# Patch embedding, time mixing, expert mixture, two-layer LSTM and quantized feed-forward

A Trainium2 kernel in raw Bass, and a series of changes to it. Each change is traced through the code, then its result is given.

Five engine programs run side by side and are ordered by counting semaphores. Four chunks of input are convolved, pooled, projected and normalized into eight row tiles, and then pass through time mixing and an expert mixture in two groups. A two-layer LSTM follows for 16 steps: the tensor engine forms gate sums, the scalar engine applies exponentials and tanh, and the vector engine updates the cells and writes the hidden states into the two-slot buffers `hs0` and `hs1`. Gpsimd zeroes those buffers early and copies each layer 1 state from `hs1` into `yt`, counting the zeroing of `hs1` and the copies on `y_copied`, while `l_h[1]` counts the layer 1 states. A feed-forward stage with block-scaled fp4 rounding then writes eight result tiles through the two slots of `res`, which the sync engine stores to `out`.

## The inputs

The reference program's inputs, by name, type and shape:

~~~text
x: float32 [64, 256, 256]
L0_tok_conv_w: float32 [256, 256, 16]
L0_tok_conv_b: float32 [256]
L0_tok_proj_w: float32 [256, 768]
L0_tok_proj_b: float32 [256]
L0_tok_ln_g: float32 [256]
L0_tok_ln_b: float32 [256]
L0_tok_pos_table: float32 [4096, 256]
L0_attn_time_decay: float32 [256]
L0_attn_time_first: float32 [256]
L0_attn_time_mix_k: float32 [256]
L0_attn_time_mix_v: float32 [256]
L0_attn_time_mix_r: float32 [256]
L0_attn_Wk: float32 [256, 256]
L0_attn_Wv: float32 [256, 256]
L0_attn_Wr: float32 [256, 256]
L0_attn_Wo: float32 [256, 256]
L0_ffn_gate_w: float32 [256, 8]
L0_ffn_gate_b: float32 [8]
L0_ffn_expert_w: float32 [8, 256, 256]
L0_ffn_expert_b: float32 [8, 256]
L1_attn_w_ih_0: float32 [1024, 256]
L1_attn_w_hh_0: float32 [1024, 256]
L1_attn_b_0: float32 [1024]
L1_attn_w_ih_1: float32 [1024, 256]
L1_attn_w_hh_1: float32 [1024, 256]
L1_attn_b_1: float32 [1024]
L1_attn_proj_w: float32 [256, 256]
L1_attn_proj_b: float32 [256]
L1_attn_ln_g: float32 [256]
L1_attn_ln_b: float32 [256]
L1_ffn_w_gate: float32 [704, 256]
L1_ffn_w_up: float32 [704, 256]
L1_ffn_w_down: float32 [256, 704]
~~~

## The kernel

This version passes the check below. Parts that the changes do not touch are left out, as marked.

~~~python
from contextlib import ExitStack
import concourse.bass as bass
from concourse import mybir
F32 = mybir.dt.float32
I32 = mybir.dt.int32
ALU = mybir.AluOpType
ACT = mybir.ActivationFunctionType
AX_X = mybir.AxisListType.X
P = 128
SEQ, T, D = 64, 16, 256
BS = 16
ROWS = SEQ * T
TILES = ROWS // P
DC = D // P
CH = 4
CR = ROWS // CH
CT = CR // P
KQ = 4
G = 2
GR = ROWS // G
GT = GR // P
GS = SEQ // G
TP = T + 1
E = 8
H4 = 4 * D // P
INNER = 704
HALF = INNER // 2
IC = (INNER + P - 1) // P
GU = 2 * INNER // P
BLK = 16
EPS = 1e-5
RSQRT_SEED = float(0x5F3759DF)
STICKY = 1.0 - 2.0 ** -23
MAGIC = 2.0 ** 22
def program(nc, a, out):
    with ExitStack() as ctx:
        def sb(name, shape, dt=F32):
            return ctx.enter_context(nc.sbuf_tensor(name, shape, dt))
        def sem(name):
            return ctx.enter_context(nc.semaphore(name))
# ... lines 41 to 55 left out
        er = arena[:, 20864:21888].rearrange("p (c r) -> p c r", c=DC)
        gx = arena[:, 12416:20608].rearrange("p (t m b) -> p t m b", t=T, m=H4)
        experts = arena[:, 21888:25984].rearrange("p (c e d) -> p c e d", c=DC, e=E)
        wgu_t = arena[:, 25984:28800].rearrange("p (c i) -> p c i", c=DC)
        xtp = sb("xtp", [P, DC, SEQ, TP])
        xt = sb("xt", [P, DC, ROWS])
        comb = sb("comb", [P, 2, 6, CR])
        mean = sb("mean", [P, 2, DC * CR])
        ss = sb("ss", [P, 2, DC, CR])
        projw = sb("projw", [P, 6, D])
        attw = sb("attw", [P, 4, DC, D])
        lprojw = sb("lprojw", [P, DC, D])
        gatew = sb("gatew", [P, DC, E])
        expb = sb("expb", [E, D])
        wd_t = sb("wd_t", [P, IC, D])
        ewm = sb("ewm", [P, DC, GS * TP])
        h = sb("h", [P, TILES, D])
        xn = sb("xn", [P, TILES, D])
        ident = sb("ident", [P, P])
        rows = sb("rows", [P, 6, D])
        pos = sb("pos", [P, D])
        gateb = sb("gateb", [P, E])
        cols = sb("cols", [P, 6, DC])
        ewu = sb("ewu", [P, 2, DC])
        lbias0 = sb("lbias0", [P, H4])
        lbias1 = sb("lbias1", [P, H4])
        bst = sb("bst", [P, TILES, 6])
        mv = sb("mv", [P, TILES, 2])
        rs = sb("rs", [P, 4, TILES])
        lg = sb("lg", [P, 3, GT, E])
        lgs = sb("lgs", [P, 3, GT])
        wT = sb("wT", [E, GR])
        ones8 = sb("ones8", [P, 1])
        hs0 = sb("hs0", [P, 2, DC, SEQ])
        hs1 = sb("hs1", [P, 2, DC, SEQ])
        cst = sb("cst", [P, 2, DC * SEQ])
        ff = arena[:, 21888:24704].rearrange("p (a i) -> p a i", a=4)
        gat = ff[:, 0:2, 0:512]
        act = ff[:, 2:4, 0:512]
        ltmp = arena[:, 24704:25728].rearrange("p (l a b) -> p l a b", l=2, a=4)
        bsc = sb("bsc", [P, 2, 192])
        ps = ctx.enter_context(nc.psum_tensor("ps", [P, 8, 512], F32))
        yt = comb[:, :, :, :].rearrange("p a b c -> p (a b c)")[:, 0:2048].rearrange("p (c s t) -> p c s t", c=DC, s=SEQ)
        hqt = comb[:, :, :, :].rearrange("p a b c -> p (a b c)")[:, 2048:2048 + IC * P].rearrange("p (c r) -> p c r", c=IC)
        res = mean[:, :, :]
        xflat = xtp[:, :, :, :].rearrange("p c s t -> p (c s t)")
        xtp4 = xflat[:, 0:2048].rearrange("p (j d) -> p j d", j=TILES)
        x_in = [[sem(f"x_in{s}_{q}") for q in range(KQ)] for s in range(2)]
        convw_in = [sem(f"convw_in{q}") for q in range(KQ)]
        small_in = sem("small_in")
        attw_in = sem("attw_in")
        experts_in = sem("experts_in")
        ffw_in = sem("ffw_in")
        lstm_in = sem("lstm_in")
        out_done = [sem("out_done0"), sem("out_done1")]
        ident_made = sem("ident_made")
        conv_ready = sem("conv_ready")
        conv_used = sem("conv_used")
        mean_ready = sem("mean_ready")
        max_ready = sem("max_ready")
        dev_ready = sem("dev_ready")
        sq_ready = sem("sq_ready")
        ss_ready = sem("ss_ready")
        std_ready = sem("std_ready")
        proj_ready = sem("proj_ready")
        proj_read = sem("proj_read")
        affine_in = sem("affine_in")
        affine_out = sem("affine_out")
        xn1_ready = sem("xn1_ready")
        xt1_turned = sem("xt1_turned")
        xtp_ready = sem("xtp_ready")
        pads_made = sem("pads_made")
        decay_exp = sem("decay_exp")
        mix_ready = sem("mix_ready")
        kvr_ready = sem("kvr_ready")
        exp_ready = sem("exp_ready")
        ekv_ready = sem("ekv_ready")
        rw_ready = sem("rw_ready")
        wo_ready = sem("wo_ready")
        xn2_ready = sem("xn2_ready")
        xt2_turned = sem("xt2_turned")
        xt2_ready = sem("xt2_ready")
        logits_ready = sem("logits_ready")
        logits_max = sem("logits_max")
        logits_exp = sem("logits_exp")
        gates_ready = sem("gates_ready")
        gates_turned = sem("gates_turned")
        wT_ready = sem("wT_ready")
        expert_ready = sem("expert_ready")
        expert_used = sem("expert_used")
        ebias_ready = sem("ebias_ready")
        xn3_ready = sem("xn3_ready")
        xt3_turned = sem("xt3_turned")
        xt3_ready = sem("xt3_ready")
        gx_sum = sem("gx_sum")
        gx_ready = sem("gx_ready")
        wq_scale = sem("wq_scale")
        wq_unit = sem("wq_unit")
        wq_magic = sem("wq_magic")
        wq_ready = sem("wq_ready")
        wq_turned = sem("wq_turned")
        wqt_ready = sem("wqt_ready")
        state_zero = sem("state_zero")
        l_sum = [sem("l0_sum"), sem("l1_sum")]
        l_pre = [sem("l0_pre"), sem("l1_pre")]
        l_act = [sem("l0_act"), sem("l1_act")]
        l_cell = [sem("l0_cell"), sem("l1_cell")]
        cell_part = [sem("l0_cell_part"), sem("l1_cell_part")]
        l_tanh = [sem("l0_tanh"), sem("l1_tanh")]
        l_h = [sem("l0_h"), sem("l1_h")]
        y_copied = sem("y_copied")
        lp_ready = sem("lp_ready")
        lp_bias = sem("lp_bias")
        gelu_ready = sem("gelu_ready")
        aff5_in = sem("aff5_in")
        aff5_out = sem("aff5_out")
        xq_ready = sem("xq_ready")
        xqt_turned = sem("xqt_turned")
        xqt_ready = sem("xqt_ready")
        gu_ready = sem("gu_ready")
        silu_ready = sem("silu_ready")
        gu_used = sem("gu_used")
        hq_ready = sem("hq_ready")
        hqt_turned = sem("hqt_turned")
        hqt_ready = sem("hqt_ready")
        down_ready = sem("down_ready")
        res_ready = sem("res_ready")
        dve_chain = sem("dve_chain")
        pool_chain = sem("pool_chain")
        act_chain = sem("act_chain")
        def bc(ap, shape):
            return ap.to_broadcast(shape)
        block = ctx.enter_context(nc.Block())
        @block.sync
        def _(sp):
            n = 0
            for q in range(KQ):
                sp.dma_start(convw[:, q * 4:q * 4 + 4], a["convw"][:, q * 4:q * 4 + 4]).then_inc(convw_in[q], 16)
                sp.dma_start(xin[:, 0, q * 4:q * 4 + 4], a["x"][0, q]).then_inc(x_in[0][q], 16)
            for q in range(KQ):
                sp.dma_start(xin[:, 1, q * 4:q * 4 + 4], a["x"][1, q]).then_inc(x_in[1][q], 16)
            sp.dma_start(attw[:], a["attw"]).then_inc(attw_in, 16)
            for c in range(2, CH):
                for q in range(KQ):
                    if q == 0:
                        sp.wait_ge(conv_ready, c - 1)
                        sp.wait_ge(max_ready, c - 1)
                        sp.wait_ge(dev_ready, 4 * (c - 1))
                    sp.dma_start(xin[:, c % 2, q * 4:q * 4 + 4], a["x"][c, q]).then_inc(x_in[c % 2][q], 16)
            sp.wait_ge(conv_ready, CH)
            sp.wait_ge(max_ready, CH)
            sp.wait_ge(dev_ready, 4 * CH)
            sp.wait_ge(ss_ready, 4 * CH)
            sp.dma_start(experts, a["experts"]).then_inc(experts_in, 16)
            sp.dma_start(w_gu, a["w_gu"]).then_inc(ffw_in, 16)
            sp.dma_start(w_dn, a["w_dn"]).then_inc(ffw_in, 16)
            sp.dma_start(lstm_w, a["lstm_w"]).then_inc(lstm_in, 16)
            for j in range(TILES):
                sp.wait_ge(res_ready, j + 1)
                sp.dma_start(out[j], res[:, j % 2, 0:D]).then_inc(out_done[j % 2], 16)
            for s in range(2):
                sp.wait_ge(out_done[s], 8 * TILES)
        @block.gpsimd
        def _(pool):
            count = [0]
            def link(ins):
                count[0] += 1
                ins.then_inc(pool_chain, 1)
                pool.wait_ge(pool_chain, count[0])
            link(pool.memset(ident[:], 0.0))
            pool.affine_select(out=ident[:], in_=ident[:], compare_op=ALU.not_equal, fill=1.0, base=0,
                               pattern=[[-1, P]], channel_multiplier=1).then_inc(ident_made, 1)
            pool.memset(xtp[:, :, :, 0:1], 0.0).then_inc(pads_made, 1)
            pool.memset(hs0[:], 0.0).then_inc(state_zero, 1)
            pool.memset(hs1[:], 0.0).then_inc(y_copied, 1)
            pool.memset(cst[:], 0.0).then_inc(state_zero, 1)
            pool.wait_ge(small_in, NSMALL * 16)
            link(pool.tensor_tensor(pos[:], pos[:], rows[:, 2, :], ALU.add))
            for c in range(CH + 1):
                if c < CH:
                    for u in range(4):
                        n = 4 * c + u
                        cc, r0 = u // 2, (u % 2) * P
                        if u == 0:
                            pool.wait_ge(mean_ready, c + 1)
                        if n >= 2:
                            pool.wait_ge(ss_ready, n - 1)
                        pool.tensor_tensor(
                            dev[:, n % 2], xin[:, c % 2, :, cc, r0:r0 + P],
                            bc(mean[:, c % 2, cc * CR + r0:cc * CR + r0 + P].unsqueeze(1), [P, BS, P]),
                            ALU.subtract).then_inc(dev_ready, 1)
                if c >= 1:
                    for j in range(2 * (c - 1), 2 * c):
                        pool.wait_ge(affine_in, j + 1)
                        link(pool.tensor_tensor(h[:, j], h[:, j], rows[:, 1, :], ALU.mult))
                        pool.tensor_tensor(h[:, j], h[:, j], pos[:], ALU.add).then_inc(affine_out, 1)
            pool.wait_ge(ss_ready, 4 * CH)
            pool.wait_ge(conv_ready, CH)
            ekz = ek[:, :, :].rearrange("p c (s t) -> p c s t", t=TP)
            ekvz = ekv[:, :, :].rearrange("p c (s t) -> p c s t", t=TP)
            pool.wait_ge(max_ready, CH)
            pool.memset(ekz[:, :, :, 0:1], 0.0).then_inc(pads_made, 1)
            pool.memset(ekvz[:, :, :, 0:1], 0.0).then_inc(pads_made, 1)
            for t in range(T):
                pool.wait_ge(l_h[1], t + 1)
                pool.tensor_copy(yt[:, :, :, t], hs1[:, t % 2]).then_inc(y_copied, 1)
            for j in range(TILES):
                pool.wait_ge(aff5_in, j + 1)
                link(pool.tensor_tensor(xn[:, j], xn[:, j], rows[:, 4, :], ALU.mult))
                link(pool.tensor_tensor(xn[:, j], xn[:, j], rows[:, 5, :], ALU.add))
                pool.tensor_tensor(h[:, j], h[:, j], xn[:, j], ALU.add).then_inc(aff5_out, 1)
        @block.scalar
        def _(act_e):
            e = act_e
            NS = [0]
            def small(dst, src):
                NS[0] += 1
                e.dma_start(dst, src).then_inc(small_in, 16)
            small(cols[:], a["cols"])
            small(projw[:], a["projw"])
            for i, name in enumerate(["tok_proj_b", "tok_ln_g", "tok_ln_b", "l_proj_b", "l_ln_g", "l_ln_b"]):
                small(rows[:, i, :], a[name].to_broadcast([P, D]))
            for s in range(P // T):
                small(pos[s * T:(s + 1) * T, :], a["pos"])
            small(gateb[:], a["gate_b"].to_broadcast([P, E]))
            small(gatew[:], a["gate_w"])
            small(expb[:], a["expert_b"])
            small(lbias0[:], a["l_b0"])
            small(lbias1[:], a["l_b1"])
            small(lprojw[:], a["lprojw"])
            assert NS[0] == NSMALL
            e.wait_ge(small_in, NSMALL * 16)
            def finish_chunk(c):
                if c >= 2:
                    e.wait_ge(proj_ready, c - 1)
                e.wait_ge(conv_ready, c + 1)
                for o in range(DC):
                    e.activation(comb[:, c % 2, o], ps[:, 2 * (c % 2) + o, 0:CR], ACT.Identity,
                                 bias=cols[:, 0, o:o + 1]).then_inc(conv_used, 1)
                e.wait_ge(ss_ready, 4 * c + 4)
                e.activation(comb[:, c % 2, 2:4], ss[:, c % 2], ACT.Sqrt, scale=1.0 / (BS - 1)).then_inc(std_ready, 1)
            def evacuate_xtp(c):
                e.wait_ge(xt1_turned, c + 1)
                if c == 0:
                    e.wait_ge(pads_made, 1)
                for cc in range(DC):
                    ins = e.activation(xtp[:, cc, c * 16:(c + 1) * 16, 1:TP],
                                 ps[:, 5 + c % 2, cc * CR:(cc + 1) * CR].rearrange("p (s t) -> p s t", s=16),
                                 ACT.Identity)
                ins.then_inc(xtp_ready, 1)
            for c in range(CH):
                for u in range(4):
                    n = 4 * c + u
                    e.wait_ge(dev_ready, n + 1)
                    e.activation(dev[:, n % 2], dev[:, n % 2], ACT.Square).then_inc(sq_ready, 1)
                finish_chunk(c)
                if c >= 1:
                    evacuate_xtp(c - 1)
            evacuate_xtp(CH - 1)
# ... lines 315 to 362 left out
            def lstm_act(l, n):
                e.wait_ge(l_pre[l], n)
                G_, A_ = gat[:, l], act[:, l]
                e.activation(A_[:, 0:256], G_[:, 0:256], ACT.Exp).then_inc(l_act[l], 1)
                e.activation(A_[:, 256:384], G_[:, 256:384], ACT.Tanh).then_inc(l_act[l], 1)
                e.activation(A_[:, 384:512], G_[:, 384:512], ACT.Tanh, scale=0.5).then_inc(l_act[l], 1)
            def lstm_tanh(l, n):
                e.wait_ge(l_cell[l], n)
                e.activation(ltmp[:, l, 3, :], cst[:, l], ACT.Tanh).then_inc(l_tanh[l], 1)
# ... lines 372 to 379 left out
            lstm_tanh(1, T)
            for j in range(TILES):
                e.wait_ge(lp_bias, j + 1)
                e.activation(xtp4[:, j], xtp4[:, j], ACT.Gelu).then_inc(gelu_ready, 1)
            for i in range(TILES // 2):
                e.wait_ge(xqt_turned, i + 1)
                e.activation(xt[:, :, 2 * i * P:(2 * i + 2) * P], ps[:, 4 + i].rearrange("p (c r) -> p c r", c=DC),
                             ACT.Identity).then_inc(xqt_ready, 1)
            for j in range(TILES):
                for hf in range(2):
                    n = 2 * j + hf
# ... lines 391 to 402 left out
        def _(e):
            count = [0]
            def link(ins):
                count[0] += 1
                ins.then_inc(dve_chain, 1)
                e.wait_ge(dve_chain, count[0])
            def stats(src, j):
                link(e.bn_stats(bst[:, j], src))
                return e.bn_aggr(mv[:, j], bst[:, j])
            def rsqrt(j0, n):
                v, y, t = rs[:, 0, j0:j0 + n], rs[:, 1, j0:j0 + n], rs[:, 2, j0:j0 + n]
                link(e.tensor_scalar(v, mv[:, j0:j0 + n, 1], EPS, None, ALU.add))
                link(e.tensor_scalar(t.bitcast(I32), v.bitcast(I32), 1, None, ALU.logical_shift_right))
                link(e.tensor_scalar(y.bitcast(I32), t.bitcast(I32), -1.0, RSQRT_SEED, ALU.mult, ALU.add))
                for _ in range(3):
                    link(e.tensor_tensor(t, y, y, ALU.mult))
                    link(e.scalar_tensor_tensor(t, t, -0.5, v, ALU.mult, ALU.mult))
                    link(e.scalar_tensor_tensor(y, t, 1.5, y, ALU.add, ALU.mult))
            def normalize(dst, src, j):
                return e.tensor_scalar(dst, src, mv[:, j, 0:1], rs[:, 1, j:j + 1], ALU.subtract, ALU.mult)
            def layernorm(dst, src, j0, n, done):
                for j in range(j0, j0 + n):
                    link(stats(src(j), j))
                rsqrt(j0, n)
                for j in range(j0, j0 + n):
                    normalize(dst(j), src(j), j).then_inc(done, 1)
            def tok(c):
                e.wait_ge(proj_ready, c + 1)
                for i in range(2):
                    j = 2 * c + i
                    ins = e.tensor_tensor(h[:, j], ps[:, 4, i * D:(i + 1) * D], rows[:, 0, :], ALU.add)
                    if i == 0:
                        link(ins)
                    else:
                        ins.then_inc(proj_read, 1)
                e.wait_ge(proj_read, c + 1)
                layernorm(lambda j: h[:, j], lambda j: h[:, j], 2 * c, 2, affine_in)
            def tok2(c):
                e.wait_ge(affine_out, 2 * c + 2)
                layernorm(lambda j: xn[:, j], lambda j: h[:, j], 2 * c, 2, xn1_ready)
# ... lines 443 to 472 left out
            def mixes(g):
                e.wait_ge(xtp_ready, 2 * g + 2)
                if g:
                    e.wait_ge(kvr_ready, 3 * g)
                for cc in range(DC):
                    x1 = xtp[:, cc, g * GS:(g + 1) * GS, 1:TP]
                    x0 = xtp[:, cc, g * GS:(g + 1) * GS, 0:T]
                    d = sa[:, cc, 0:GR].rearrange("p (s t) -> p s t", t=T)
                    link(e.tensor_tensor(d, x1, x0, ALU.subtract))
                    for i, m in enumerate((xk, xv, xr)):
                        e.scalar_tensor_tensor(m[:, cc].rearrange("p (s t) -> p s t", t=T), d,
                                               cols[:, 3 + i, cc:cc + 1], x0, ALU.mult, ALU.add).then_inc(mix_ready, 1)
# ... lines 485 to 506 left out
                    def cur(b):
                        return b[:, cc].rearrange("p (s t) -> p s t", t=TP)[:, :, 1:TP]
                    def before(b):
                        return b[:, cc].rearrange("p (s t) -> p s t", t=TP)[:, :, 0:T]
                    def flat(b):
                        return b[:, cc].rearrange("p (s t) -> p s t", t=T)
# ... lines 513 to 522 left out
            def after_wo(g):
                e.wait_ge(wo_ready, g + 1)
                for j in range(GT * g, GT * g + GT):
                    i = j - GT * g
                    link(e.tensor_tensor(h[:, j], h[:, j], ps[:, 6 + i // 2, (i % 2) * D:(i % 2 + 1) * D], ALU.add))
                layernorm(lambda j: xn[:, j], lambda j: h[:, j], GT * g, GT, xn2_ready)
# ... lines 529 to 570 left out
            def fp4(x, n, tmp, s, ready):
                nb = n // BLK
                xb = x.rearrange("p (b k) -> p b k", k=BLK)
                tb = tmp.rearrange("p (b k) -> p b k", k=BLK)
                scale, inv = bsc[:, s, 0:nb], bsc[:, s, nb:2 * nb]
                link(e.tensor_reduce(scale, xb, AX_X, ALU.max, apply_absolute_value=True))
                link(e.tensor_scalar(scale, scale, 1.0 / 6.0, 1e-12, ALU.mult, ALU.max))
                link(e.reciprocal(inv, scale))
                link(e.tensor_scalar(inv, inv, STICKY, None, ALU.mult))
                link(e.tensor_tensor(xb, xb, bc(inv.unsqueeze(2), [P, nb, BLK]), ALU.mult))
                link(e.tensor_scalar(tmp.bitcast(I32), x.bitcast(I32), 0x7F800000, 0x00400000,
                                     ALU.bitwise_and, ALU.bitwise_or))
                link(e.tensor_scalar(tmp, tmp, 1.5, MAGIC, ALU.max, ALU.mult))
                link(e.tensor_tensor(x, x, tmp, ALU.add))
                link(e.tensor_tensor(x, x, tmp, ALU.subtract))
                e.tensor_tensor(xb, xb, bc(scale.unsqueeze(2), [P, nb, BLK]), ALU.mult).then_inc(ready, 1)
            mixes(0)
            wkv(0)
            mixes(1)
            after_wo(0)
            wkv(1)
            moe(0)
            after_wo(1)
            moe(1)
            e.wait_ge(ffw_in, 32)
            e.wait_ge(wo_ready, G)
            for j, n in ((0, 6), (6, 5)):
                fp4(w_gu[:, j:j + n].rearrange("p j k -> p (j k)"), n * D, xflat[:, 0:n * D], 0, wq_ready)
                e.wait_ge(wq_ready, 1 if j == 0 else 2)
            fp4(w_dn.rearrange("p c i -> p (c i)"), DC * INNER, xflat[:, 0:DC * INNER], 0, wq_ready)
            e.wait_ge(wq_ready, 3)
            e.wait_ge(state_zero, 2)
            e.wait_ge(y_copied, 1)
            def lstm_pre(l, n, t):
                if l == 0:
                    add = gx[:, bass.ds(t, 1)].rearrange("p a m b -> p (a m) b")
                else:
                    add = bc(lbias1[:].unsqueeze(2), [P, H4, SEQ])
                e.wait_ge(l_sum[l], n)
                e.tensor_tensor(gat[:, l].rearrange("p (m b) -> p m b", m=H4),
                                ps[:, l].rearrange("p (m b) -> p m b", m=H4), add, ALU.add).then_inc(l_pre[l], 1)
            def lstm_cell(l, n, slot):
                ei, ef, tg, to = (act[:, l, 128 * i:128 * (i + 1)] for i in range(4))
                e.wait_ge(l_act[l], n * 3 - 2)
                e.tensor_tensor(ltmp[:, l, 0], ef, cst[:, l], ALU.mult).then_inc(cell_part[l], 1)
                e.wait_ge(l_act[l], n * 3 - 1)
                e.tensor_tensor(ltmp[:, l, 1], ei, tg, ALU.mult).then_inc(cell_part[l], 1)
                e.wait_ge(cell_part[l], n * 3 - 1)
                e.tensor_tensor(cst[:, l], ltmp[:, l, 0], ltmp[:, l, 1], ALU.add).then_inc(l_cell[l], 1)
                e.wait_ge(l_act[l], n * 3)
                e.tensor_scalar(ltmp[:, l, 2], act[:, l, 384:512], 0.5, 0.5, ALU.mult, ALU.add).then_inc(cell_part[l], 1)
                e.wait_ge(l_tanh[l], n)
                e.wait_ge(cell_part[l], n * 3)
                if l == 1:
                    e.wait_ge(y_copied, n - 1)
                e.tensor_tensor((hs0, hs1)[l][:, slot].rearrange("p c b -> p (c b)"), ltmp[:, l, 2], ltmp[:, l, 3],
                                ALU.mult).then_inc(l_h[l], 1)
            e.wait_ge(gx_ready, 2 * H4)
            lstm_pre(0, 1, 0)
            lstm_cell(0, 1, 0)
            with e.Fori(1, T - 1, 2) as t:
                for k in range(2):
                    lstm_pre(0, t + (k + 1), t + k)
                    lstm_cell(0, t + (k + 1), (1 + k) % 2)
                    lstm_pre(1, t + k, None)
                    lstm_cell(1, t + k, k % 2)
            lstm_pre(0, T, T - 1)
            lstm_cell(0, T, 1)
            for n in (T - 1, T):
                lstm_pre(1, n, None)
                lstm_cell(1, n, (n - 1) % 2)
            for j in range(TILES):
                e.wait_ge(lp_ready, j // 2 + 1)
                e.tensor_tensor(xtp4[:, j], ps[:, 2 + j // 2, (j % 2) * D:(j % 2 + 1) * D], rows[:, 3, :],
                                ALU.add).then_inc(lp_bias, 1)
            for g in range(G):
                for j in range(GT * g, GT * g + GT):
                    e.wait_ge(gelu_ready, j + 1)
                    link(e.tensor_tensor(xn[:, j], xn[:, j], xtp4[:, j], ALU.add))
                layernorm(lambda j: xn[:, j], lambda j: xn[:, j], GT * g, GT, aff5_in)
            def last_norm(g):
                e.wait_ge(aff5_out, GT * g + GT)
                for j in range(GT * g, GT * g + GT):
                    link(stats(h[:, j], j))
                rsqrt(GT * g, GT)
                for j in range(GT * g, GT * g + GT):
                    link(normalize(xn[:, j], h[:, j], j))
                    fp4(xn[:, j], D, ff[:, 0, 0:D], j % 2, xq_ready)
                e.wait_ge(xq_ready, GT * g + GT)
            last_norm(0)
            last_norm(1)
            for j in range(TILES):
                for hf in range(2):
                    n = 2 * j + hf
                    e.wait_ge(silu_ready, n + 1)
                    if hf == 0 and j:
                        e.wait_ge(hqt_turned, j)
                    x = ff[:, 0, hf * HALF:(hf + 1) * HALF]
                    e.tensor_tensor(x, ff[:, 3, hf * HALF:(hf + 1) * HALF], ps[:, 2 * (n % 2) + 1, 0:HALF],
                                    ALU.mult).then_inc(gu_used, 1)
                    e.wait_ge(gu_used, n + 1)
                    fp4(x, HALF, ff[:, 1, 0:HALF], hf, hq_ready)
                    e.wait_ge(hq_ready, n + 1)
                e.wait_ge(down_ready, j + 1)
                if j >= 2:
                    e.wait_ge(out_done[j % 2], 16 * (j // 2))
                e.tensor_tensor(res[:, j % 2, 0:D], h[:, j], ps[:, 6 + j % 2, 0:D], ALU.add).then_inc(res_ready, 1)
        @block.tensor
        def _(e):
            def chain(dst, pairs):
                for i, (w, x) in enumerate(pairs):
                    ins = e.matmul(dst, w, x, start=(i == 0), stop=(i == len(pairs) - 1))
                return ins
            def tok(c):
                if c == 0:
                    e.wait_ge(small_in, NSMALL * 16)
                else:
                    e.wait_ge(proj_read, c)
                e.wait_ge(conv_used, 2 * c + 2)
                e.wait_ge(max_ready, c + 1)
                e.wait_ge(std_ready, c + 1)
                for i in range(2):
                    ins = chain(ps[:, 4, i * D:(i + 1) * D],
                                [(comb[:, c % 2, k, i * P:(i + 1) * P], projw[:, k]) for k in range(6)])
                ins.then_inc(proj_ready, 1)
            def turn(c):
                if c == 0:
                    e.wait_ge(ident_made, 1)
                e.wait_ge(xn1_ready, 2 * c + 2)
                if c >= 2:
                    e.wait_ge(xtp_ready, c - 1)
                for cc in range(DC):
                    for i in range(2):
                        ins = e.transpose(ps[:, 5 + c % 2, cc * CR + i * P:cc * CR + (i + 1) * P],
                                          xn[:, 2 * c + i, cc * P:(cc + 1) * P], ident[:])
                ins.then_inc(xt1_turned, 1)
            for c in range(CH):
                if c >= 2:
                    e.wait_ge(conv_used, 2 * (c - 1))
                for k in range(BS):
                    if k % 4 == 0:
                        e.wait_ge(x_in[c % 2][k // 4], 16 * (c // 2 + 1))
                        if c == 0:
                            e.wait_ge(convw_in[k // 4], 16)
                    for cc in range(DC):
                        for o in range(DC):
                            ins = e.matmul(ps[:, 2 * (c % 2) + o, 0:CR], convw[:, k, cc, o * P:(o + 1) * P],
                                           xin[:, c % 2, k, cc], start=(k == 0 and cc == 0),
                                           stop=(k == BS - 1 and cc == DC - 1))
                    if k == 5 and c >= 1:
                        tok(c - 1)
                ins.then_inc(conv_ready, 1)
                if c >= 1:
                    turn(c - 1)
            tok(CH - 1)
            turn(CH - 1)
            def kvr(g):
                if g == 0:
                    e.wait_ge(attw_in, 16)
                    e.wait_ge(conv_used, 2 * CH)
# ... lines 731 to 740 left out
            def wo(g):
                e.wait_ge(rw_ready, g + 1)
                for i in range(GT):
                    ins = chain(ps[:, 6 + i // 2, (i % 2) * D:(i % 2 + 1) * D],
                                [(rw[:, cc, i * P:(i + 1) * P], attw[:, 3, cc]) for cc in range(DC)])
                ins.then_inc(wo_ready, 1)
            def turn_group(g, done):
                for cc in range(DC):
                    for i in range(GT):
                        ins = e.transpose(ps[:, 6 + cc, i * P:(i + 1) * P],
                                          xn[:, GT * g + i, cc * P:(cc + 1) * P], ident[:])
                ins.then_inc(done, 1)
# ... lines 753 to 787 left out
            wo(0)
            moe(0)
            e.wait_ge(xn3_ready, GT)
            wo(1)
            moe(1)
            for g in range(G):
                e.wait_ge(xn3_ready, GT * (g + 1) if g else TILES)
                if g:
                    e.wait_ge(xt3_ready, g)
                turn_group(g, xt3_turned)
            e.wait_ge(xt3_ready, G)
            e.wait_ge(lstm_in, 16)
            for n in range(2 * H4):
                m, hf = n % H4, n // H4
                if n >= 4:
                    e.wait_ge(gx_ready, n - 3)
                chain(ps[:, n % 4], [(lstm_w[:, 0, cc, m * P:(m + 1) * P], xt[:, cc, hf * GR:(hf + 1) * GR])
                                     for cc in range(DC)]).then_inc(gx_sum, 1)
            e.wait_ge(wq_ready, 3)
            for n in range(3):
                if n:
                    e.wait_ge(wqt_ready, n)
                for cc in range(DC):
                    for i in range(min(4, GU - 4 * n)):
                        ins = e.transpose(ps[:, 4 + cc, i * P:(i + 1) * P], w_gu[:, 4 * n + i, cc * P:(cc + 1) * P], ident[:])
                ins.then_inc(wq_turned, 1)
            e.wait_ge(wqt_ready, 3)
            for i in range(3):
                for k in range(2):
                    ic = 2 * i + k
                    w = min(P, INNER - ic * P)
                    for c in range(DC):
                        ins = e.transpose(ps[0:w, 4 + i, k * D + c * P:k * D + (c + 1) * P],
                                          w_dn[:, c, ic * P:ic * P + w], ident[:])
                ins.then_inc(wq_turned, 1)
            def gates(l, hprev0, hprev1):
                for m in range(H4):
                    cs = slice(m * P, (m + 1) * P)
                    if l == 0:
                        pairs = [(lstm_w[:, 1, cc, cs], hprev0[:, cc]) for cc in range(DC)]
                    else:
                        pairs = [(lstm_w[:, 3, cc, cs], hprev1[:, cc]) for cc in range(DC)]
                        pairs += [(lstm_w[:, 2, cc, cs], hprev0[:, cc]) for cc in range(DC)]
                    ins = chain(ps[:, l, m * SEQ:(m + 1) * SEQ], pairs)
                ins.then_inc(l_sum[l], 1)
            e.wait_ge(gx_ready, 2 * H4)
            e.wait_ge(state_zero, 2)
            e.wait_ge(y_copied, 1)
            gates(0, hs0[:, 1], None)
            def layer0(t, slot):
                e.wait_ge(l_h[0], t)
                gates(0, hs0[:, slot], None)
            def layer1(t, slot):
                e.wait_ge(l_h[0], t + 1)
                e.wait_ge(l_h[1], t)
                gates(1, hs0[:, slot], hs1[:, 1 - slot])
            with e.Fori(1, T - 1, 2) as t:
                layer0(t, 0)
                layer1(t - 1, 0)
                layer0(t + 1, 1)
                layer1(t, 1)
            layer0(T - 1, 0)
            layer1(T - 2, 0)
            layer1(T - 1, 1)
            e.wait_ge(y_copied, T + 1)
            for j in range(TILES):
                ins = chain(ps[:, 2 + j // 2, (j % 2) * D:(j % 2 + 1) * D],
                            [(yt[:, cc, 8 * j:8 * j + 8, :].rearrange("p s t -> p (s t)"), lprojw[:, cc])
                             for cc in range(DC)])
                if j % 2:
                    ins.then_inc(lp_ready, 1)
            for i in range(TILES // 2):
                e.wait_ge(xq_ready, 2 * i + 2)
                for cc in range(DC):
                    for k in range(2):
                        ins = e.transpose(ps[:, 4 + i, cc * D + k * P:cc * D + (k + 1) * P],
                                          xn[:, 2 * i + k, cc * P:(cc + 1) * P], ident[:])
                ins.then_inc(xqt_turned, 1)
            e.wait_ge(wqt_ready, 7)
            def gate_up(j):
                if j % 2 == 0:
                    e.wait_ge(xqt_ready, j // 2 + 1)
                for hf in range(2):
                    n = 2 * j + hf
                    if n >= 2:
                        e.wait_ge(gu_used, n - 1)
                    for k in range(2):
                        ins = chain(ps[:, 2 * (n % 2) + k, 0:HALF],
                                    [(xt[:, cc, j * P:(j + 1) * P],
                                      wgu_t[:, cc, k * INNER + hf * HALF:k * INNER + (hf + 1) * HALF])
                                     for cc in range(DC)])
                    ins.then_inc(gu_ready, 1)
            gate_up(0)
            for j in range(TILES):
                if j + 1 < TILES:
                    gate_up(j + 1)
                e.wait_ge(hq_ready, 2 * j + 2)
                if j == 0:
                    e.wait_ge(xqt_ready, TILES // 2)
                else:
                    e.wait_ge(hqt_ready, 3 * j)
                for ic in range(IC):
                    w = min(P, INNER - ic * P)
                    ins = e.transpose(ps[0:w, 4 + ic // 4, (ic % 4) * P:(ic % 4 + 1) * P],
                                      ff[:, 0, ic * P:ic * P + w], ident[:])
                ins.then_inc(hqt_turned, 1)
                e.wait_ge(hqt_ready, 3 * j + 3)
                if j >= 2:
                    e.wait_ge(res_ready, j - 1)
                pairs = [(hqt[0:min(P, INNER - ic * P), ic], wd_t[0:min(P, INNER - ic * P), ic]) for ic in range(IC)]
                chain(ps[:, 6 + j % 2, 0:D], pairs).then_inc(down_ready, 1)
NSMALL = 22
def kernel(**inputs):
# ... lines 901 to 904 left out
    def halves(w):
        return w.reshape(w.shape[0] // P, P, w.shape[1]).transpose(1, 0, 2)
    def column(v):
        return v.reshape(-1, P).T
# ... lines 909 to 937 left out
    aps = {k: nc.dram_tensor("in_" + k, v.shape, mybir.dt.from_np(v.dtype), kind="ExternalInput").ap() for k, v in arrays.items()}
    out = nc.dram_tensor("out", (TILES, P, D), F32, kind="ExternalOutput").ap()
# ... lines 940 to 943 left out
~~~

## The check

Each version is built for the chip and then run in the instruction-level simulator with its race detector on. The run must end, and the outputs must be finite and agree with the reference within bounds. A version can fail by a data race (a PSUM bank conflict among them), a semaphore race, a deadlock, NaN or inf, wrong values, a read of memory that it has not written, or a refusal by the build. The simulator fills memory that was never written with NaN and refuses most reads of bytes that still belong to an earlier tile.

## Change 1, to the kernel above

~~~diff
--- before.py
+++ after.py
@@ -622,7 +622,7 @@
                 e.wait_ge(l_tanh[l], n)
                 e.wait_ge(cell_part[l], n * 3)
                 if l == 1:
-                    e.wait_ge(y_copied, n - 1)
+                    e.wait_ge(y_copied, n)
                 e.tensor_tensor((hs0, hs1)[l][:, slot].rearrange("p c b -> p (c b)"), ltmp[:, l, 2], ltmp[:, l, 3],
                                 ALU.mult).then_inc(l_h[l], 1)
             e.wait_ge(gx_ready, 2 * H4)
~~~

In `lstm_cell`, the layer 1 wait on `y_copied` before the write to `hs1` rises from `n - 1` to `n`. Two things are to be checked: whether the copy that brings `y_copied` to `n` needs only `l_h[1]` increments that the vector engine makes before this wait, and whether every earlier read of the `hs1` slot is finished when step `n` overwrites it.

`pool.memset(hs1[:], 0.0).then_inc(y_copied, 1)` brings `y_copied` to 1, and copy `t` brings it to `t + 2`. The value `n` is therefore reached by copy `n - 2`, which waits for `l_h[1]` at `n - 1`. Layer 1 cell `n - 1` makes that increment, and the vector program issues it before cell `n`. For `n = 1` the memset is enough; for `n = 16` copy 14 needs `l_h[1]` at 15. Nothing the copy needs stands behind the wait, so no circle closes.

Cell `n` writes slot `(n - 1) % 2`. Gpsimd last reads that slot in copy `n - 3`, and `y_copied` at `n` covers copies 0 to `n - 2`. The tensor engine reads it in the gates of `layer1(n - 2, ...)`. `lstm_pre(1, n, ...)` has already waited for `l_sum[1]` at `n`, which the gates of `layer1(n - 1, ...)` make, and the Trainium skill's page "TensorE: Matmul & The Clock Gate" has matmuls complete in program order. Both readers are finished when the slot is overwritten.

Verdict: it passes the check.

Result: the version passed the check.

## Change 2, to the kernel above

~~~diff
--- before.py
+++ after.py
@@ -107,7 +107,7 @@
         experts_in = sem("experts_in")
         ffw_in = sem("ffw_in")
         lstm_in = sem("lstm_in")
-        out_done = [sem("out_done0"), sem("out_done1")]
+        out_done = sem("out_done")
         ident_made = sem("ident_made")
         conv_ready = sem("conv_ready")
         conv_used = sem("conv_used")
@@ -212,9 +212,8 @@
             sp.dma_start(lstm_w, a["lstm_w"]).then_inc(lstm_in, 16)
             for j in range(TILES):
                 sp.wait_ge(res_ready, j + 1)
-                sp.dma_start(out[j], res[:, j % 2, 0:D]).then_inc(out_done[j % 2], 16)
-            for s in range(2):
-                sp.wait_ge(out_done[s], 8 * TILES)
+                sp.dma_start(out[j], res[:, j % 2, 0:D]).then_inc(out_done, 16)
+            sp.wait_ge(out_done, 16 * TILES)
         @block.gpsimd
         def _(pool):
             count = [0]
@@ -673,7 +672,7 @@
                     e.wait_ge(hq_ready, n + 1)
                 e.wait_ge(down_ready, j + 1)
                 if j >= 2:
-                    e.wait_ge(out_done[j % 2], 16 * (j // 2))
+                    e.wait_ge(out_done, 16 * (j - 1))
                 e.tensor_tensor(res[:, j % 2, 0:D], h[:, j], ps[:, 6 + j % 2, 0:D], ALU.add).then_inc(res_ready, 1)
         @block.tensor
         def _(e):
~~~

The two semaphores of `out_done` become one, which all the output stores increment, and the waits before a `res` write and at the end are recounted. Two things are to be checked: whether the final wait for `16 * TILES` covers every store, and whether `out_done` at `16 * (j - 1)` implies that store `j - 2` has finished reading `res[:, j % 2]`.

The sync engine issues `TILES` = 8 stores, and each adds 16 to `out_done`, 128 in all. `sp.wait_ge(out_done, 16 * TILES)` asks for 128, so every increment of every store must have arrived. The final wait covers all stores.

At `j = 2` the vector engine waits for `out_done` at 16 and then overwrites `res[:, 0, 0:D]`, which store 0 reads. Store 0 is issued after `res_ready` reaches 1 and store 1 after it reaches 2. The vector engine makes both increments without any wait on `out_done`, and the sync engine waits for nothing between the two stores except `res_ready`. Both stores can be in flight, with 32 increments on their way to one semaphore.

The Trainium skill's page "DMA: Bandwidth & Descriptors" states that a transfer's engines finish independently and that a later transfer can fill the count of an earlier one. The 16 can come partly from store 1, so store 0 may still be reading slot 0 when tile 2 is written there.

Verdict: it fails with a semaphore race.

Result: the version failed with a semaphore race.

~~~text
SemaphoreRace: DVE (I-2220) waits for semaphore $117 out_done >= 16, which can be met by SP (I-88) (incremented it to 16) and also by SP (I-90) (incremented it to 32): on hardware the wait may pass after either.
~~~

## Change 3, on top of change 1

~~~diff
--- before.py
+++ after.py
@@ -227,7 +227,8 @@
                                pattern=[[-1, P]], channel_multiplier=1).then_inc(ident_made, 1)
             pool.memset(xtp[:, :, :, 0:1], 0.0).then_inc(pads_made, 1)
             pool.memset(hs0[:], 0.0).then_inc(state_zero, 1)
-            pool.memset(hs1[:], 0.0).then_inc(y_copied, 1)
+            pool.memset(hs1[:, 0], 0.0).then_inc(y_copied, 1)
+            pool.memset(hs1[:, 1], 0.0).then_inc(l_h[1], 1)
             pool.memset(cst[:], 0.0).then_inc(state_zero, 1)
             pool.wait_ge(small_in, NSMALL * 16)
             link(pool.tensor_tensor(pos[:], pos[:], rows[:, 2, :], ALU.add))
@@ -839,7 +840,7 @@
                 gates(0, hs0[:, slot], None)
             def layer1(t, slot):
                 e.wait_ge(l_h[0], t + 1)
-                e.wait_ge(l_h[1], t)
+                e.wait_ge(l_h[1], t + 1)
                 gates(1, hs0[:, slot], hs1[:, 1 - slot])
             with e.Fori(1, T - 1, 2) as t:
                 layer0(t, 0)
~~~

The memset of `hs1` is split by slot, with slot 1 counted on `l_h[1]` instead of `y_copied`, and the `l_h[1]` wait in `layer1` rises by one. Two things are to be checked: whether the wait in `layer1` covers both the memset and the preceding cell's write, and whether gpsimd's `l_h[1]` wait implies that `hs1[:, t % 2]` holds step `t`'s output before the copy into `yt`.

The memset of `hs1[:, 1]` brings `l_h[1]` to 1, and layer 1 cell `n` then brings it to `n + 1`. `layer1(0, 0)` waits for 1 and reads slot 1. Cell 1 cannot supply that count, because it follows `lstm_pre(1, ...)`, which waits for the `l_sum[1]` increment of these same gates. `layer1(t, slot)` waits for `t + 1`, the count of cell `t`, whose slot it reads. This wait covers the memset and the preceding cell.

Gpsimd still has `pool.wait_ge(l_h[1], t + 1)`. At `t = 0` it asks for 1, which gpsimd's own memset supplies. Copy 0 reads `hs1[:, 0]`, but the cell that writes step 0 there brings `l_h[1]` to 2.

That cell has `n = 1` and waits for `y_copied` at 1, which the memset of slot 0 gives; copy 0 brings it only to 2. Nothing orders copy 0's read against cell 1's write of the same slot, and the copy can carry zeros into `yt`. Every later `t` is short by the same one count.

Verdict: it fails with a data race.

Result: the version failed with a data race.

~~~text
RaceCondition: Single-core race (core 0)
WRITE(hs1) without proper synchronization with prior op READ(hs1) which is Pool instruction #48, but this WRITE is only synchronized with Pool instructions through #47.
Prior Instruction I-192 :  PL TensorCopy wait:S[l1_h]>=1 out=[dt.float32@comb_set:[[3072, 128], [16, 128]]] in=[dt.float32@hs1_set:[[256, 128], [1, 128]]]  update:S[y_copied]++1
Current Instruction I-1607 : DVE TensorTensor wait:S[y_copied]>=R[DVE_DVE___fori_1554_i_snap_1557] out=[dt.float32@hs1_set:[[256, 128], [1, 128]]] in=[dt.float32@arena_set+25472:[[28800, 128], [1, 128]], dt.float32@arena_set+25600:[[28800, 128], [1, 128]]] op=AluOpType.mult  update:S[l1_h]++1
~~~

## Change 4, on top of change 1

This one passes the check and is taken as given; later changes start from it.

~~~diff
--- before.py
+++ after.py
@@ -227,7 +227,8 @@
                                pattern=[[-1, P]], channel_multiplier=1).then_inc(ident_made, 1)
             pool.memset(xtp[:, :, :, 0:1], 0.0).then_inc(pads_made, 1)
             pool.memset(hs0[:], 0.0).then_inc(state_zero, 1)
-            pool.memset(hs1[:], 0.0).then_inc(y_copied, 1)
+            pool.memset(hs1[:, 0], 0.0).then_inc(y_copied, 1)
+            pool.memset(hs1[:, 1], 0.0).then_inc(l_h[1], 1)
             pool.memset(cst[:], 0.0).then_inc(state_zero, 1)
             pool.wait_ge(small_in, NSMALL * 16)
             link(pool.tensor_tensor(pos[:], pos[:], rows[:, 2, :], ALU.add))
@@ -257,7 +258,7 @@
             pool.memset(ekz[:, :, :, 0:1], 0.0).then_inc(pads_made, 1)
             pool.memset(ekvz[:, :, :, 0:1], 0.0).then_inc(pads_made, 1)
             for t in range(T):
-                pool.wait_ge(l_h[1], t + 1)
+                pool.wait_ge(l_h[1], t + 2)
                 pool.tensor_copy(yt[:, :, :, t], hs1[:, t % 2]).then_inc(y_copied, 1)
             for j in range(TILES):
                 pool.wait_ge(aff5_in, j + 1)
@@ -839,7 +840,7 @@
                 gates(0, hs0[:, slot], None)
             def layer1(t, slot):
                 e.wait_ge(l_h[0], t + 1)
-                e.wait_ge(l_h[1], t)
+                e.wait_ge(l_h[1], t + 1)
                 gates(1, hs0[:, slot], hs1[:, 1 - slot])
             with e.Fori(1, T - 1, 2) as t:
                 layer0(t, 0)
~~~

## Change 5, on top of change 4

~~~diff
--- before.py
+++ after.py
@@ -623,7 +623,7 @@
                 e.wait_ge(l_tanh[l], n)
                 e.wait_ge(cell_part[l], n * 3)
                 if l == 1:
-                    e.wait_ge(y_copied, n)
+                    e.wait_ge(y_copied, n - 1)
                 e.tensor_tensor((hs0, hs1)[l][:, slot].rearrange("p c b -> p (c b)"), ltmp[:, l, 2], ltmp[:, l, 3],
                                 ALU.mult).then_inc(l_h[l], 1)
             e.wait_ge(gx_ready, 2 * H4)
~~~

In `lstm_cell`, the layer 1 wait on `y_copied` before the write to `hs1` goes from `n` back to `n - 1`. Two things are to be checked: whether the first cell write to `hs1[:, 1]` is ordered after the memset of that slot, and whether `y_copied` at `n - 1` covers the last copy out of the slot that step `n` overwrites.

Cell 2 is the first to write `hs1[:, 1]`, and its wait is now for `y_copied` at 1, which the memset of slot 0 alone satisfies. The memset of slot 1 increments `l_h[1]`. `layer1(0, 0)` waits for `l_h[1]` at 1 before the gates that increment `l_sum[1]`, and `lstm_pre(1, ...)` for step 1 waits for `l_sum[1]` at 1 ahead of both cells in the vector program. The memset of slot 1 is thus ordered before cell 2's write through the tensor engine. For cell 1 the wait is for 0, but `e.wait_ge(y_copied, 1)` before the loop already covers the memset of slot 0.

Copy `t` brings `y_copied` to `t + 2`, so `n - 1` means that copies 0 to `n - 3` are finished. Cell `n` overwrites slot `(n - 1) % 2`, and copy `n - 3` is the last one to read that slot before it; for `n = 3` that is copy 0 and a count of 2. Copy `n - 2` may still be running, but it reads the other slot.

Verdict: it passes the check.

Result: the version passed the check.
